# A change to a kernel

A Trainium2 kernel in raw Bass for eight cores. Each change is traced through the code before it is run; then its result is given, and at the end why.

## The inputs

From the reference program:

~~~python
kernel_name = 'mk_seq_postln_d1_jaxref_1024_3ed59e'
def setup_inputs(seed: int = 0):
    np.random.seed(seed)
    _w = jnp.asarray
    def _L0_attn_setup():
        import jax, jax.numpy as jnp
        import numpy as np
        import math
        D_MODEL = 1024
        N_HEADS = 16
        HEAD_DIM = D_MODEL // N_HEADS
        ROT_DIM = min(32, D_MODEL // 4)
        def _xavier(key, fan_in, fan_out):
            lim = math.sqrt(6.0 / (fan_in + fan_out))
            return jax.random.uniform(key, (fan_in, fan_out), jnp.float32, -lim, lim)
        key = jax.random.key(seed)
        ks = jax.random.split(key, 6)
        x = jax.random.normal(ks[0], (2, 2048, D_MODEL), jnp.float32)
        Wq = _xavier(ks[1], D_MODEL, D_MODEL)
        Wk = _xavier(ks[2], D_MODEL, D_MODEL)
        Wv = _xavier(ks[3], D_MODEL, D_MODEL)
        Wr = _xavier(ks[4], D_MODEL, N_HEADS * ROT_DIM)
        Wo = _xavier(ks[5], D_MODEL, D_MODEL)
        z = jnp.zeros((D_MODEL,), jnp.float32)
        zr = jnp.zeros((N_HEADS * ROT_DIM,), jnp.float32)
        return {'x': x, 'Wq': Wq, 'bq': z, 'Wk': Wk, 'bk': z, 'Wv': Wv, 'bv': z, 'Wr': Wr, 'br': zr, 'Wo': Wo, 'bo': z}
    _L0_attn_in = _L0_attn_setup()
    def _L0_ffn_setup():
        import jax, jax.numpy as jnp
        import numpy as np
        B, S, D, O, E, K = (4, 2048, 1024, 1024, 8, 2)
        key = jax.random.key(seed)
        ks = jax.random.split(key, 5)
        scale_in = 1.0 / np.sqrt(D)
        x = jax.random.normal(ks[0], (B, S, D), dtype=jnp.float32)
        gate_w = jax.random.uniform(ks[1], (E, D), jnp.float32, -scale_in, scale_in)
        gate_b = jax.random.uniform(ks[2], (E,), jnp.float32, -scale_in, scale_in)
        expert_w = jax.random.uniform(ks[3], (E, D, O), jnp.float32, -scale_in, scale_in)
        expert_b = jax.random.uniform(ks[4], (E, O), jnp.float32, -scale_in, scale_in)
        return {'x': x, 'gate_w': gate_w, 'gate_b': gate_b, 'expert_w': expert_w, 'expert_b': expert_b}
    _L0_ffn_in = _L0_ffn_setup()
    _d = {
        "L0_attn_x": _L0_attn_in["x"],
        "L0_attn_Wq": _L0_attn_in["Wq"],
        "L0_attn_bq": _L0_attn_in["bq"],
        "L0_attn_Wk": _L0_attn_in["Wk"],
        "L0_attn_bk": _L0_attn_in["bk"],
        "L0_attn_Wv": _L0_attn_in["Wv"],
        "L0_attn_bv": _L0_attn_in["bv"],
        "L0_attn_Wr": _L0_attn_in["Wr"],
        "L0_attn_br": _L0_attn_in["br"],
        "L0_attn_Wo": _L0_attn_in["Wo"],
        "L0_attn_bo": _L0_attn_in["bo"],
        "L0_ffn_gate_w": _L0_ffn_in["gate_w"],
        "L0_ffn_gate_b": _L0_ffn_in["gate_b"],
        "L0_ffn_expert_w": _L0_ffn_in["expert_w"],
        "L0_ffn_expert_b": _L0_ffn_in["expert_b"],
    }
    _x0 = _d["L0_attn_x"]
    _d["L0_attn_x"] = jax.random.normal(jax.random.fold_in(jax.random.key(seed), 1), (4, 4096, 1024), dtype=_x0.dtype)
    del _x0
    return _d
~~~

## The kernel

This version passes the check below. Parts that the changes do not touch are left out, as marked.

~~~python
import math
import numpy as np
from contextlib import ExitStack
import concourse.bass as bass
import concourse.mybir as mybir
from concourse.bass_utils import run_bass_kernel_spmd
F32 = mybir.dt.float32
BF16 = mybir.dt.bfloat16
U32 = mybir.dt.uint32
AF = mybir.ActivationFunctionType
ALU = mybir.AluOpType
AX = mybir.AxisListType
B, S, D = 4, 4096, 1024
H, DH, DR = 16, 64, 32
DC = DH + DR
SCALE = 1.0 / math.sqrt(DC)
E = 8
SQ = S // 2
# ... lines 19 to 21 left out
NTC = SQ // 128
# ... lines 23 to 28 left out
KQV = V1 + VL
NCST = 328
NT = 39
def declare(nc):
# ... lines 33 to 39 left out
    t["out"] = nc.dram_tensor("out", [SQ, D], F32, kind="ExternalOutput")
    t["ks"] = nc.dram_tensor("ks", [D, 2 * S], BF16)
    t["rs"] = nc.dram_tensor("rs", [H * DR, 2 * S], BF16)
    t["qs"] = nc.dram_tensor("qs", [D, 2 * SQ], BF16)
    t["nk"] = nc.dram_tensor("nk", [H, S // 2], BF16)
# ... lines 45 to 51 stand in the diff
    def __init__(self, nc, st):
        self.nc, self.st = nc, st
    def sb(self, name, shape, dt=F32):
        return self.st.enter_context(self.nc.sbuf_tensor(name, shape, dt))
    def ps(self, name, shape):
        return self.st.enter_context(self.nc.psum_tensor(name, shape, F32))
    def sem(self, name):
        return self.st.enter_context(self.nc.semaphore(name))
# ... lines 60 to 63 left out
            "c1024": m.sb("c1024", [128, 1]), "ceps": m.sb("ceps", [128, 1]),
            "czero": m.sb("czero", [128, 1]), "cneg": m.sb("cneg", [128, 1]),
            "cone": m.sb("cone", [128, 1]), "cn30": m.sb("cn30", [128, 1])}
def phase1(nc, t, c, ao, kqv0, s_vst, s_head0):
# ... lines 68 to 71 left out
    with ExitStack() as st:
# ... lines 73 to 105 left out
        s_xh, s_xl = m.sem("s_xh"), m.sem("s_xl")
# ... lines 107 to 126 left out
        def bias(kind, co):
# ... lines 128 to 132 left out
        with nc.Block() as blk:
            @blk.tensor
            def _(e):
# ... lines 136 to 141 left out
                def norms(gt, ic):
                    k = first_ev(gt) + ic
                    kind = chunks(gt)[ic][0]
                    e.wait_ge(s_sq, k + 1)
                    if ic == 0:
                        e.wait_ge(s_em, 3)
                        if gt > 0:
                            e.wait_ge(s_mk, gt)
                    col = ic if kind != "q" else ic - 12
                    em = emat[:, col * 128:col * 128 + 128]
                    sq = sqb[k % 4][:, :]
                    if kind == "k":
                        e.matmul(nk_ps[:, :], em, sq, start=(ic == 0), stop=False).then_inc(s_nk, 1)
                    elif kind == "r":
                        if gt < NQ:
                            if ic == 8 and gt > 0:
                                e.wait_ge(s_nqs, gt)
                            e.matmul(nq_ps[:, :], em, sq, start=(ic == 8), stop=False)
                        e.matmul(nk_ps[:, :], em, sq, start=False, stop=(ic == 11)).then_inc(s_nk, 1)
                    else:
                        mm = e.matmul(nq_ps[:, :], em, sq, start=False, stop=(ic == 19))
                        mm.then_inc(s_nk, 1)
# ... lines 164 to 195 left out
            def _(e):
# ... lines 197 to 214 left out
                for gt in range(NKV):
                    cl = chunks(gt)
                    for (ic, (kind, co)) in enumerate(cl):
# ... lines 218 to 224 left out
                        if kind != "v":
# ... lines 226 to 228 left out
                            e.activation(ev[k % 4][:, 0:512], ps, AF.Identity,
                                         bias=bias(kind, co)).then_inc(s_eh, 1)
                            if k >= 4:
                                e.wait_ge(s_nk, k - 3)
                            e.activation(sqb[k % 4][:, :], ps, AF.Square,
                                         bias=bias(kind, co)).then_inc(s_sq, 1)
# ... lines 235 to 249 left out
            def _(e):
# ... lines 251 to 305 left out
            def _(e):
# ... lines 307 to 380 left out
            def _(e):
# ... lines 382 to 426 left out
def phase2(nc, t, c, ao, kqv0, s_wo, s_a0, s_vst, s_head0):
# ... lines 428 to 432 left out
    with ExitStack() as st:
# ... lines 434 to 441 left out
        rec = m.sb("rec", [128, 8])
# ... lines 443 to 452 left out
        with nc.Block() as blk:
            @blk.sync
            def _(e):
# ... lines 456 to 475 left out
            def _(e):
# ... lines 477 to 534 left out
            def _(e):
# ... lines 536 to 547 left out
                for it in range(NIT):
# ... lines 549 to 553 left out
                    e.activation(p32[it % NP][:, :], sc_ps[it % 2][:, :], AF.Exp,
                                 scale=SCALE).then_inc(s2e, 1)
# ... lines 556 to 563 left out
            def _(e):
                def normalise(bi):
# ... lines 566 to 571 left out
                    t3 = tot[:, :].rearrange("p (q d) -> p q d", q=8, d=DH)
                    e.tensor_add(t3, o3[:, :, 0:DH], o3[:, :, DH + 1:VW]).then_inc(s2nr, 1)
                    e.wait_ge(s2nr, 2 * bi + 2)
                    dst = ao[:, qb * 8 * D:(qb + 1) * 8 * D].rearrange("p (q d) -> p q d", q=8, d=D)
                    r3 = rec[:, :].rearrange("p (q o) -> p q o", q=8, o=1).to_broadcast([128, 8, DH])
                    e.tensor_mul(t3, t3, r3).then_inc(s2nm, 1)
# ... lines 578 to 581 left out
                    e.tensor_add(dst[:, :, hh * DH:hh * DH + DH], t3, b3).then_inc(s2no, 1)
                for it in range(0, NIT, 2):
# ... lines 584 to 595 left out
                    if it == NIT - 12:
                        e.wait_ge(s2ah, 1)
                        e.tensor_sub(a0row[:, D:2 * D], ao[:, 0:D], a0row[:, 0:D]).then_inc(s2al, 1)
# ... lines 599 to 605 stand in the diff
        cst = m.sb("cst_sb", [128, NCST])
        triu = m.sb("triu", [128, 128], BF16)
        wring = m.sb("wring", [128, 4 * 8192], BF16)
        whalf = [kqv0[:, 0:8192], kqv0[:, 8192:16384]] + [wring[:, i * 8192:(i + 1) * 8192] for i in range(4)]
        aT = [kqv0[:, 18432:20480], wring[:, 0:2048], wring[:, 2048:4096]]
# ... lines 611 to 617 left out
        xrow = [m.sb(f"xrow{i}", [128, 2 * D], BF16) for i in range(2)]
        xT2 = kqv0[:, 16384:16384 + 4 * D]
        xT = [xT2[:, i * 2 * D:(i + 1) * 2 * D] for i in range(2)]
        ysb2 = m.sb("ysb", [128, 2 * D])
        ysb = [ysb2[:, i * D:(i + 1) * D] for i in range(2)]
# ... lines 623 to 628 left out
        st6 = [m.sb(f"st6{i}", [128, 16]) for i in range(2)]
# ... lines 630 to 638 left out
        wcmp = ysb2[:, 1280:1280 + 7 * (NT + 1)]
        wexp = m.sb("wexp", [128, NT + 1])
        wsame = m.sb("wsame", [128, NT])
        wrow = m.sb("wrow", [128, NT])
# ... lines 643 to 650 stand in the diff
        tok_i = m.sb("tok_i", [128, NCOL], U32)
# ... lines 652 to 657 stand in the diff
        def inner(x, n, k):
            return x.rearrange("p (t o) -> p t o", t=n, o=1).to_broadcast([128, n, k])
        def outer(x, n, k):
# ... lines 661 to 672 stand in the diff
        s_xq = [m.sem("s_xq0"), m.sem("s_xq1")]
        s_ta = [m.sem(f"s_ta{i}") for i in range(3)]
        s_ht = [m.sem("s_ht0"), m.sem("s_ht1")]
        s_xb, s_ah, s_al, s_y, s_s1 = m.sem("s_xb"), m.sem("s_ah"), m.sem("s_al"), m.sem("s_y"), m.sem("s_s1")
        s_sq, s_ln, s_rc, s_sd, s_h1 = m.sem("s_sq"), m.sem("s_ln"), m.sem("s_rc"), m.sem("s_sd"), m.sem("s_h1")
# ... lines 678 to 706 stand in the diff
                e.dma_start(cst[:, :], t["cst"][:, :]).then_inc(s_cst, 16)
                e.dma_start(gw_f[:, :], t["gw_fm"][:, :]).then_inc(s_cst, 16)
# ... lines 709 to 714 left out
                def turn_attn(tc):
                    e.wait_ge(s_al, tc)
                    if tc >= 3:
                        e.wait_ge(s_y, 2 * tc - 4)
# ... lines 719 to 726 stand in the diff
                                          ).then_inc(s_ht[tc % 2], 16)
                own_rows(0)
# ... lines 729 to 737 left out
                h1_out(NTC - 1)
                e.wait_ge(s_y, 2 * NTC)
# ... lines 740 to 758 stand in the diff
                                         bass.IndirectOffsetOnAxis(ap=widx[:, j:j + 1], axis=0),
                                         bounds_check=wlast, oob_is_err=False
                                         ).then_inc(s_w[2 * b + ot], 16)
                def bias_rows(i):
                    j, b = tile_of(i), buffer_of(i)
                    e.indirect_dma_start(ebt[b][:, :], None, t["eb"][:, :],
                                         bass.IndirectOffsetOnAxis(ap=eidx[:, j:j + 1], axis=0),
                                         bounds_check=elast, oob_is_err=False
# ... lines 767 to 793 stand in the diff
                token_rows(0)
# ... lines 795 to 837 stand in the diff
                    o = ot * 8192 + j * 1024 + hl * 512
                    return kqv0[:, o:o + 512]
# ... lines 840 to 845 left out
                def project(tc):
                    for ot in range(2):
# ... lines 848 to 855 left out
                        split_product(bk[2 + slot % 3][:, :],
                                      lambda j: a[:, j * 128:j * 128 + 128],
                                      lambda j: a[:, D + j * 128:D + j * 128 + 128],
                                      lambda j: wo(ot, 0, j), lambda j: wo(ot, 1, j)).then_inc(s_y, 1)
# ... lines 860 to 878 left out
                e.wait_ge(s_mb, 1)
                e.wait_ge(s_tri, 1)
                e.wait_ge(s_lg, NTC)
# ... lines 882 to 886 left out
                mm.then_inc(s_rk, 1)
                for k in range(32):
                    if k % 16 == 0:
                        e.wait_ge(s_ab, 4 * (k // 16 + 1))
                    mm = e.matmul(bk[6][:, 0:2 * NCOL], amat[:, k, :], bmat[:, k, :],
# ... lines 892 to 899 stand in the diff
                        for j in range(8):
                            o = hl * D + j * 128
                            tp = e.transpose(out[:, j * 128:j * 128 + 128],
                                             xrow[i % 2][:, o:o + 128], c["idb"][:, :])
                        tp.then_inc(sem, 1)
                e.wait_ge(s_tok, 1)
                gather_transposes(0)
                for i in range(NT):
# ... lines 908 to 910 left out
                    for ot in range(2):
# ... lines 912 to 914 left out
                        if ot == 0:
                            e.wait_ge(s_xtl, i + 1)
                            e.wait_ge(s_xth, i + 1)
                        if q >= 4:
                            e.wait_ge(s_ye, q - 3)
                        split_product(bk[q % 4][:, :],
# ... lines 921 to 923 left out
                                      lambda j: w[:, j * 1024 + 512:j * 1024 + 1024]).then_inc(s_ym, 1)
            @blk.scalar
            def _(e):
                def attn_hi(tc):
                    if tc >= 3:
                        e.wait_ge(s_ta[(tc - 2) % 3], a_turned(tc - 2))
                    e.copy(arow[tc % 2][:, 0:D], ao[:, tc * D:(tc + 1) * D]).then_inc(s_ah, 1)
# ... lines 931 to 937 stand in the diff
                e.copy(gw_h[:, :], gw_f[:, :]).then_inc(s_gwh, 1)
                attn_hi(1)
                attn_hi(2)
                for tc in range(NTC):
# ... lines 942 to 946 left out
                    e.activation(sq3, s1b[tc % 2], AF.Square, accum_out=st3[tc % 2][:, 2:3]).then_inc(s_sq, 1)
                    e.wait_ge(s_rc, tc + 1)
                    e.activation(st3[tc % 2][:, 7:8], st3[tc % 2][:, 6:7], AF.Sqrt).then_inc(s_sd, 1)
# ... lines 950 to 980 stand in the diff
                    e.wait_ge(s_ah, tc)
                    e.tensor_sub(arow[tc % 2][:, D:2 * D], ao[:, tc * D:(tc + 1) * D],
                                 arow[tc % 2][:, 0:D]).then_inc(s_al, 1)
                def logits_out(tc):
                    e.wait_ge(s_lgm, tc + 1)
                    e.tensor_add(lg[:, tc * 8:tc * 8 + 8], bk[7][:, 0:8], gb_b[:, :]).then_inc(s_lg, 1)
                def stats(sv, s_step, n):
                    e.tensor_scalar(sv[:, 3:4], sv[:, 0:1], sv[:, 1:2], c["c1024"][:, :], op0=ALU.add,
                                    op1=ALU.mult).then_inc(s_step, 1)
                    e.wait_ge(s_step, n + 1)
                    e.tensor_mul(sv[:, 4:5], sv[:, 3:4], sv[:, 3:4]).then_inc(s_step, 1)
                    e.wait_ge(s_step, n + 2)
                    e.scalar_tensor_tensor(sv[:, 5:6], sv[:, 2:3], c["c1024"][:, :], sv[:, 4:5], op0=ALU.mult,
                                           op1=ALU.subtract).then_inc(s_step, 1)
                    e.wait_ge(s_step, n + 3)
                    e.tensor_add(sv[:, 4:5], sv[:, 5:6], c["ceps"][:, :]).then_inc(s_step, 1)
# ... lines 997 to 1002 left out
                for tc in range(NTC):
                    sv = st3[tc % 2]
                    if tc + 3 < NTC:
                        attn_lo(tc + 3)
                    for ot in range(2):
# ... lines 1008 to 1012 left out
                        e.scalar_tensor_tensor(s1b[tc % 2][:, o], bk[2 + (2 + 2 * tc + ot) % 3][:, :],
                                               c["czero"][:, :], xq[tc % 2][:, o], op0=ALU.add, op1=ALU.add,
                                               accum_out=sv[:, ot:ot + 1]).then_inc(s_s1, 1)
# ... lines 1016 to 1081 left out
                e.tensor_scalar(colf[:, :], slots[:, :], 1.0 / 128.0, -0.498, op0=ALU.mult,
                                op1=ALU.add).then_inc(s_rt, 1)
                e.wait_ge(s_rt, 23)
                e.tensor_scalar(colf[:, :], colf[:, :], 12582912.0, -12582912.0, op0=ALU.add,
                                op1=ALU.add).then_inc(s_rt, 1)
                e.wait_ge(s_rt, 24)
                e.scalar_tensor_tensor(rowf[:, :], colf[:, :], -128.0, slots[:, :], op0=ALU.mult,
                                       op1=ALU.add).then_inc(s_rt, 1)
                e.wait_ge(s_rt, 25)
                for h in range(2):
                    k = slice(16 * h, 16 * h + 16)
                    b = bmat[:, k, :]
                    e.tensor_tensor(amat[:, k, :], outer(IO, 16, 128), inner(rowf[:, k], 16, 128),
                                    ALU.is_equal).then_inc(s_ab, 1)
                    e.tensor_tensor(b[:, :, 0:NCOL], outer(IO[:, 0:NCOL], 16, NCOL), inner(colf[:, k], 16, NCOL),
                                    ALU.is_equal).then_inc(s_ab, 1)
                    e.wait_ge(s_ab, 4 * h + 2)
                    e.tensor_scalar(b[:, :, NCOL:2 * NCOL], b[:, :, 0:NCOL], PI, None,
                                    op0=ALU.mult).then_inc(s_ab, 1)
                    e.wait_ge(s_ab, 4 * h + 3)
                    e.tensor_tensor(b[:, :, 0:NCOL], b[:, :, 0:NCOL], inner(TCV[:, k], 16, NCOL),
# ... lines 1103 to 1141 stand in the diff
                    if ot == 0:
# ... lines 1143 to 1195 stand in the diff
    with ExitStack() as g:
        c = consts(nc, g)
        with ExitStack() as p:
            m = Mem(nc, p)
            ao = m.sb("ao", [128, NTC * D])
            kqv0 = m.sb("kqv0", [128, KQV], BF16)
# ... lines 1202 to 1206 left out
def constants():
    p = np.arange(128, dtype=np.float32)[:, None]
    own = np.where(np.isin(np.arange(NT), (12, 24)), 0, 4096)
# ... lines 1210 to 1216 stand in the diff
    ws = {k: np.ascontiguousarray(np.asarray(v, dtype=np.float32))
          for (k, v) in inputs.items() if k != "L0_attn_x"}
    ident = np.eye(128, dtype=np.float32)
    b_fm = np.ascontiguousarray(np.concatenate(
# ... lines 1221 to 1226 left out
    for core in range(8):
        b, half = core // 2, core % 2
        own = xs[b, half * SQ:(half + 1) * SQ]
# ... lines 1230 to 1241 left out
    for core in range(8):
# ... lines 1243 to 1245 left out
~~~

## The check

Each version is built for the chip and then run in the instruction-level simulator with its race detector on. The run must end, and the outputs must be finite and agree with the reference within bounds. A version can fail by a data race, a semaphore race, a deadlock, NaN or inf, wrong values, a read of memory that it has not written, or a refusal by the build. The simulator fills memory that was never written with NaN and refuses most reads of bytes that still belong to an earlier tile.

## Change 1, to the kernel above

~~~diff
--- before.py
+++ after.py
@@ -45,7 +45,8 @@
     t["nq"] = nc.dram_tensor("nq", [H, SQ], BF16)
     t["vscr"] = nc.dram_tensor("vscr", [128, H, VL], BF16)
     t["wsp"] = [nc.dram_tensor(f"wsp{i}", [(E + 1) * 128, 8 * D], BF16) for i in range(2)]
-    t["h1s"] = nc.dram_tensor("h1s", [SQ, 2 * D], BF16)
+    t["h1s"] = nc.dram_tensor("h1s", [SQ, D], F32)
+    t["rec"] = nc.dram_tensor("recd", [128 * 33, 4], F32)
     t["ysc"] = nc.dram_tensor("ysc", [NT * 128, D], F32)
     return t
 class Mem:
@@ -599,7 +600,7 @@
                 normalise(H * NB - 1)
 def phase34(nc, t, c, ao, kqv0, s_wo, s_a0):
     START = (0, 12, 24)
-    FIRST = 35 * 128
+    SHIFT = (32, 35)
     NCOL = NT
     with ExitStack() as st:
         m = Mem(nc, st)
@@ -643,8 +644,13 @@
         widx = m.sb("widx", [128, NT], U32)
         eidx = m.sb("eidx", [128, NT], U32)
         slots = m.sb("slots", [128, 32])
-        slot_i = m.sb("slot_i", [128, 32], U32)
-        late_i = m.sb("late_i", [128, 32], U32)
+        recs = m.sb("recs", [128, 33 * 4])
+        rect = m.sb("rect", [128, NT * 4])
+        recu, rectu = recs[:, :].bitcast(U32), rect[:, :].bitcast(U32)
+        ridx = m.sb("ridx", [128, NCOL], U32)
+        ordf = m.sb("ordf", [128, 128])
+        place = m.sb("place", [128, 32])
+        nlate = m.sb("nlate", [128, 48])
         colf = m.sb("colf", [128, 32])
         rowf = m.sb("rowf", [128, 32])
         tokf = m.sb("tokf", [128, NCOL])
@@ -652,6 +658,10 @@
         gts = m.sb("gts", [128, 48])
         amat = xT2.rearrange("p (k r) -> p k r", k=32, r=128)
         bmat = ysb2[:, :].bitcast(BF16)[:, 0:32 * 2 * NCOL].rearrange("p (k r) -> p k r", k=32, r=2 * NCOL)
+        xf = [ao[:, i * D:(i + 1) * D] for i in range(5)]
+        prow = [ao[:, (5 + i) * D:(6 + i) * D] for i in range(2)]
+        zo = [ao[:, (7 + i) * D:(8 + i) * D] for i in range(3)]
+        junk = ao[:, 10 * D:11 * D]
         bk = [m.ps(f"bank{i}", [128, 512]) for i in range(8)]
         def t3(x, n=16):
             return x.rearrange("p (t e) -> p t e", t=n)
@@ -661,12 +671,16 @@
             return x.rearrange("p (o e) -> p o e", o=1, e=k).to_broadcast([128, n, k])
         IO, W8, J128, LT = cst[:, 0:128], cst[:, 128:136], cst[:, 136:152], cst[:, 152:216]
         IOX, OWN, PI, TCV = cst[:, 216:256], cst[:, 256:295], cst[:, 295:296], cst[:, 296:328]
+        order = sorted(range(NT), key=lambda j: 3 * j - SHIFT[0] * (j >= START[1]) - SHIFT[1] * (j >= START[2]))
         def tile_of(i):
-            return START[i % 3] + i // 3 if i < 36 else i
+            return order[i]
         def buffer_of(i):
-            return i % 3 if i < 36 else 2
+            return min(order[i] // 12, 2)
         def turn_of(i):
-            return i // 3 if i < 36 else i - 24
+            return order[i] - START[buffer_of(i)]
+        def follower(i):
+            j = order[i] + 1
+            return None if j >= NT or j in START else order.index(j)
         s_cst, s_tri = m.sem("s_cst"), m.sem("s_tri")
         s_gwh, s_gwl = m.sem("s_gwh"), m.sem("s_gwl")
         s_bo = m.sem("s_bo")
@@ -678,29 +692,32 @@
         s_hi, s_lo = m.sem("s_hi"), m.sem("s_lo")
         s_hd = [m.sem("s_hd0"), m.sem("s_hd1")]
         s_lgm, s_lg = m.sem("s_lgm"), m.sem("s_lg")
-        s_rt, s_mb, s_rk, s_wx, s_sl, s_ab, s_tb, s_tok = (
-            m.sem("s_rt"), m.sem("s_mb"), m.sem("s_rk"), m.sem("s_wx"), m.sem("s_sl"), m.sem("s_ab"),
+        s_rt, s_mb, s_rk, s_wx, s_rec, s_ab, s_tb, s_tok = (
+            m.sem("s_rt"), m.sem("s_mb"), m.sem("s_rk"), m.sem("s_wx"), m.sem("s_rec"), m.sem("s_ab"),
             m.sem("s_tb"), m.sem("s_tok"))
         s_gd, s_gx, s_g = m.sem("s_gd"), m.sem("s_gx"), m.sem("s_g")
-        s_xr = [m.sem(f"s_xr{i}") for i in range(2)]
-        s_pre, s_nm, s_cm = m.sem("s_pre"), m.sem("s_nm"), m.sem("s_cm")
+        s_xr = [m.sem(f"s_xr{i}") for i in range(4)]
+        s_xh, s_xl, s_rd = m.sem("s_xh"), m.sem("s_xl"), m.sem("s_rd")
+        s_pre, s_nm = m.sem("s_pre"), m.sem("s_nm")
         s_w = [m.sem(f"s_w{i}") for i in range(6)]
         s_eb = [m.sem(f"s_eb{i}") for i in range(3)]
         s_xp, s_lq, s_xth, s_xtl = m.sem("s_xp"), m.sem("s_lq"), m.sem("s_xth"), m.sem("s_xtl")
         s_ym, s_ye = m.sem("s_ym"), m.sem("s_ye")
         s_yd = [m.sem(f"s_yd{i}") for i in range(2)]
-        s_yg = [m.sem(f"s_yg{i}") for i in range(12)]
+        s_rg = [m.sem("s_rg0"), m.sem("s_rg1")]
+        s_pg = [m.sem("s_pg0"), m.sem("s_pg1")]
+        s_od = [m.sem(f"s_od{i}") for i in range(3)]
         s_ca, s_cb, s_cq, s_cl, s_cr, s_cs, s_co = (
             m.sem("s_ca"), m.sem("s_cb"), m.sem("s_cq"), m.sem("s_cl"), m.sem("s_cr"), m.sem("s_cs"),
             m.sem("s_co"))
-        s_cd = [m.sem(f"s_cd{i}") for i in range(12)]
-        y1 = [kqv0[:, i * 2048:(i + 1) * 2048].bitcast(F32) for i in range(8)] + [
-            wring[:, i * 2048:(i + 1) * 2048].bitcast(F32) for i in range(8, 12)]
-        y2 = [wring[:, i * 2048:(i + 1) * 2048].bitcast(F32) for i in list(range(8)) + list(range(12, 16))]
         def a_turned(tc):
             return 16 * (tc // 3 + (tc % 3 > 0))
         def y_landed(n):
             return 16 * (n // 2 + 1)
+        def pair_landed(n):
+            return 16 * ((n + 1) // 2)
+        def out_landed(n):
+            return 16 * ((n + 2) // 3)
         with nc.Block() as blk:
             @blk.sync
             def _(e):
@@ -719,8 +736,10 @@
                     e.dma_start_transpose(aT[tc % 3].rearrange("p (j t) -> p j t", j=16, t=128), arow[tc % 2]
                                           ).then_inc(s_ta[tc % 3], 16)
                 def h1_out(tc):
+                    e.wait_ge(s_h1, tc + 1)
+                    e.dma_start(t["h1s"][tc * 128:(tc + 1) * 128, :], ao[:, tc * D:(tc + 1) * D]
+                                ).then_inc(s_hd[tc % 2], 16)
                     e.wait_ge(s_lo, tc + 1)
-                    e.dma_start(t["h1s"][tc * 128:(tc + 1) * 128, :], xrow[tc % 2][:, :]).then_inc(s_hd[tc % 2], 16)
                     if tc >= 2:
                         e.wait_ge(s_lgm, tc - 1)
                     e.dma_start_transpose(hT[tc % 2].rearrange("p (j t) -> p j t", j=16, t=128), xrow[tc % 2][:, :]
@@ -740,19 +759,15 @@
                 for ot in range(2):
                     e.dma_start(whalf[ot], t["wsp"][ot][0:128, :]).then_inc(s_pre, 16)
                 e.dma_start(ebt[0][:, :], t["eb"][0:1, :].to_broadcast([128, D])).then_inc(s_pre, 16)
-                for i in range(NT):
-                    j = tile_of(i)
+                e.wait_ge(s_rec, 10)
+                e.dma_start(t["rec"].rearrange("(p v) c -> p (v c)", p=128, v=33), recs[:, :]).then_inc(s_rd, 16)
+                for i in range(NT - 1):
                     e.wait_ge(s_ye, 2 * i + 2)
-                    e.dma_start(t["ysc"][j * 128:(j + 1) * 128, :], ysb[i % 2]).then_inc(s_yd[i % 2], 16)
-                for tc in range(NTC):
-                    e.wait_ge(s_co, tc + 1)
-                    e.dma_start(t["out"][tc * 128:(tc + 1) * 128, :], y1[tc % 12]).then_inc(s_cd[tc % 12], 16)
-                for i in range(12):
-                    e.wait_ge(s_cd[i], 32 if i < NTC - 12 else 16)
+                    e.dma_start(t["ysc"][i * 128:(i + 1) * 128, :], ysb[i % 2]).then_inc(s_yd[i % 2], 16)
             @blk.gpsimd
             def _(e):
                 wlast, elast = e.to_reg(E * 128 - 1), e.to_reg(E - 1)
-                early, ylast = e.to_reg(FIRST - 1), e.to_reg(NT * 128 - 1)
+                ylast, olast = e.to_reg(NT * 128 - 1), e.to_reg(SQ - 1)
                 def weight_half(i, ot):
                     j, b = tile_of(i), buffer_of(i)
                     e.indirect_dma_start(whalf[2 * b + ot], None, t["wsp"][ot][:, :],
@@ -767,27 +782,42 @@
                                          ).then_inc(s_eb[b], 16)
                 def token_rows(n):
                     j = tile_of(n)
-                    e.indirect_dma_start(xrow[n % 2][:, :], None, t["h1s"][:, :],
+                    if n >= 4:
+                        e.wait_ge(s_xl, n - 3)
+                    if n >= 6:
+                        e.wait_ge(s_ca, n - 5)
+                    e.indirect_dma_start(xf[n % 5], None, t["h1s"][:, :],
                                          bass.IndirectOffsetOnAxis(ap=tok_i[:, j:j + 1], axis=0)
-                                         ).then_inc(s_xr[n % 2], 16)
+                                         ).then_inc(s_xr[n % 4], 16)
+                def record_rows(n):
+                    j = tile_of(n)
+                    e.indirect_dma_start(rect[:, 4 * n:4 * n + 4], None, t["rec"][:, :],
+                                         bass.IndirectOffsetOnAxis(ap=ridx[:, j:j + 1], axis=0)
+                                         ).then_inc(s_rg[n % 2], 16)
+                def other_rows(n):
+                    e.wait_ge(s_rg[n % 2], pair_landed(n))
+                    e.wait_ge(s_yd[(n - 1) % 2], y_landed(n - 1))
+                    if n >= 2:
+                        e.wait_ge(s_yd[n % 2], y_landed(n - 2))
+                    if n >= 3:
+                        e.wait_ge(s_cb, 2 * (n - 2))
+                    e.indirect_dma_start(prow[n % 2], None, t["ysc"][0:n * 128, :],
+                                         bass.IndirectOffsetOnAxis(ap=rectu[:, 4 * n:4 * n + 1], axis=0),
+                                         bounds_check=ylast, oob_is_err=False).then_inc(s_pg[n % 2], 16)
+                def out_rows(n):
+                    e.wait_ge(s_co, n)
+                    if n >= 2:
+                        e.wait_ge(s_od[(n - 1) % 3], out_landed(n - 1))
+                    e.indirect_dma_start(t["out"][:, :],
+                                         bass.IndirectOffsetOnAxis(ap=rectu[:, 4 * n + 1:4 * n + 2], axis=0),
+                                         zo[n % 3], None, bounds_check=olast, oob_is_err=False
+                                         ).then_inc(s_od[n % 3], 16)
                 e.wait_ge(s_cst, 48)
                 e.tensor_scalar(triu[:, :], IO, PI, None, op0=ALU.is_gt).then_inc(s_tri, 1)
                 e.wait_ge(s_bo, 16)
                 for tc in range(NTC):
                     e.wait_ge(s_xq[tc % 2], 16 * (tc // 2 + 1))
                     e.tensor_add(xq[tc % 2], xq[tc % 2], bo_b).then_inc(s_xb, 1)
-                def choice_rows(tc, idx, last, rows):
-                    for (k, dst) in ((0, y1), (1, y2)):
-                        e.indirect_dma_start(dst[tc % 12], None, t["ysc"][0:rows, :],
-                                             bass.IndirectOffsetOnAxis(
-                                                 ap=idx[:, 2 * tc + k:2 * tc + k + 1], axis=0),
-                                             bounds_check=last, oob_is_err=False).then_inc(s_yg[tc % 12], 16)
-                def next_weights(i):
-                    for ot in range(2):
-                        e.wait_ge(s_ym, 2 * i - 5 + ot)
-                        weight_half(i, ot)
-                    e.wait_ge(s_ye, 2 * i - 4)
-                    bias_rows(i)
                 e.wait_ge(s_hd[0], 16 * (NTC // 2))
                 e.wait_ge(s_hd[1], 16 * (NTC // 2))
                 e.wait_ge(s_tok, 1)
@@ -795,43 +825,34 @@
                 token_rows(1)
                 e.wait_ge(s_wx, 2)
                 e.wait_ge(s_pre, 48)
-                for i in range(3):
-                    if i == 2:
-                        e.wait_ge(s_lq, 1)
+                for i in (0, 2, 3):
+                    if i == 3:
                         token_rows(2)
                     weight_half(i, 0)
                     weight_half(i, 1)
                     bias_rows(i)
-                for i in range(NT - 3):
-                    e.wait_ge(s_lq, i + 2)
-                    token_rows(i + 3)
-                    if i < 33:
-                        next_weights(i + 3)
-                e.wait_ge(s_sl, 2)
-                e.wait_ge(s_yd[0], y_landed(34))
-                e.wait_ge(s_yd[1], y_landed(33))
-                tc = 0
-                for i in (36, 37, 38):
-                    e.wait_ge(s_ym, 2 * i - 1)
-                    weight_half(i, 0)
-                    for _ in range(2 + i % 2):
-                        choice_rows(tc, slot_i, early, FIRST)
-                        tc += 1
-                    e.wait_ge(s_ym, 2 * i)
-                    weight_half(i, 1)
-                    e.wait_ge(s_ye, 2 * i)
-                    bias_rows(i)
-                choice_rows(tc, slot_i, early, FIRST)
-                for n in range(NT - 2, NT):
-                    e.wait_ge(s_yd[n % 2], y_landed(n))
-                for tc in range(8):
-                    e.wait_ge(s_yg[tc], 32)
-                    choice_rows(tc, late_i, ylast, NT * 128)
-                for tc in range(8, NTC):
-                    if tc >= 12:
-                        e.wait_ge(s_cd[tc % 12], 16)
-                        e.wait_ge(s_cb, 2 * (tc - 11))
-                    choice_rows(tc, slot_i, ylast, NT * 128)
+                e.wait_ge(s_tok, 2)
+                e.wait_ge(s_rd, 16)
+                for i in range(NT):
+                    if i + 3 < NT:
+                        token_rows(i + 3)
+                    if i + 1 < NT:
+                        record_rows(i + 1)
+                    if follower(i) is not None:
+                        e.wait_ge(s_ym, 2 * i + 1)
+                        weight_half(follower(i), 0)
+                    if i >= 1:
+                        other_rows(i)
+                    if follower(i) is not None:
+                        e.wait_ge(s_ym, 2 * i + 2)
+                        weight_half(follower(i), 1)
+                        e.wait_ge(s_ye, 2 * i + 2)
+                        bias_rows(follower(i))
+                    if i >= 2:
+                        out_rows(i - 1)
+                out_rows(NT - 1)
+                for n in (NT - 3, NT - 2, NT - 1):
+                    e.wait_ge(s_od[n % 3], out_landed(n))
             @blk.tensor
             def _(e):
                 def wo(ot, hl, j):
@@ -892,8 +913,8 @@
                                   start=(k == 0), stop=(k == 31))
                 mm.then_inc(s_tb, 1)
                 def gather_transposes(i):
-                    e.wait_ge(s_xr[i % 2], 16 * (i // 2 + 1))
-                    for (hl, sem, done) in ((0, s_xp, s_xth), (1, s_lq, s_xtl)):
+                    for (hl, have, sem, done) in ((0, s_xh, s_xp, s_xth), (1, s_xl, s_lq, s_xtl)):
+                        e.wait_ge(have, i + 1)
                         if i >= 2:
                             e.wait_ge(done, i - 1)
                         out = bk[4 + 2 * hl + i % 2][:, :].bitcast(BF16)
@@ -931,7 +952,6 @@
                 def h1_hi(tc):
                     e.wait_ge(s_h1, tc + 1)
                     if tc >= 2:
-                        e.wait_ge(s_hd[tc % 2], 16 * (tc // 2))
                         e.wait_ge(s_ht[tc % 2], 16 * (tc // 2))
                     e.copy(xrow[tc % 2][:, 0:D], ao[:, tc * D:(tc + 1) * D]).then_inc(s_hi, 1)
                 e.wait_ge(s_cst, 48)
@@ -950,31 +970,38 @@
                     h1_hi(tc)
                 e.wait_ge(s_gd, 1)
                 e.activation(ex[:, 0:16], mx[:, 48:64], AF.Exp).then_inc(s_gx, 1)
-                for i in range(NT):
+                def x_hi(i):
+                    e.wait_ge(s_xr[i % 4], 16 * (i // 4 + 1))
+                    if i >= 2:
+                        e.wait_ge(s_xp, i - 1)
+                    e.copy(xrow[i % 2][:, 0:D], xf[i % 5]).then_inc(s_xh, 1)
+                def x_turned(i):
                     e.wait_ge(s_xp, i + 1)
                     if i >= 2:
                         e.wait_ge(s_ym, 2 * i - 2)
                     e.copy(xT[i % 2][:, 0:D], bk[4 + i % 2][:, :].bitcast(BF16)).then_inc(s_xth, 1)
-                def norms(pr):
-                    sv = st6[pr % 2]
-                    e.wait_ge(s_nm, pr + 1)
-                    for k in range(2):
-                        y = y1[(2 * pr + k) % 12]
-                        e.activation(y, y, AF.Identity, scale=sv[:, 12 + k:13 + k], bias=sv[:, 10 + k:11 + k]
-                                     ).then_inc(s_co, 1)
-                for pr in range(NTC // 2):
-                    sv = st6[pr % 2]
-                    for k in range(2):
-                        tc = 2 * pr + k
-                        e.wait_ge(s_cb, 2 * tc + 2)
-                        if tc >= 1:
-                            e.wait_ge(s_cq, tc)
-                        e.activation(ysb[0], y1[tc % 12], AF.Square, accum_out=sv[:, 4 + k:5 + k]).then_inc(s_cq, 1)
-                    if pr >= 1:
-                        norms(pr - 1)
-                    e.wait_ge(s_cr, pr + 1)
-                    e.activation(sv[:, 14:16], sv[:, 10:12], AF.Sqrt, bias=c["ceps"][:, :]).then_inc(s_cs, 1)
-                norms(NTC // 2 - 1)
+                    e.wait_ge(s_lq, i + 1)
+                    e.copy(xT[i % 2][:, D:2 * D], bk[6 + i % 2][:, :].bitcast(BF16)).then_inc(s_xtl, 1)
+                def finish(n):
+                    sv, z = st6[n % 2], zo[n % 3]
+                    e.wait_ge(s_cb, 2 * n)
+                    if n >= 2:
+                        e.wait_ge(s_cq, n - 1)
+                    e.activation(junk, z, AF.Square, accum_out=sv[:, 2:3]).then_inc(s_cq, 1)
+                    e.wait_ge(s_cr, n)
+                    e.activation(sv[:, 7:8], sv[:, 5:6], AF.Sqrt, bias=c["ceps"][:, :]).then_inc(s_cs, 1)
+                    e.wait_ge(s_nm, n)
+                    e.activation(z, z, AF.Identity, scale=sv[:, 8:9], bias=sv[:, 9:10]).then_inc(s_co, 1)
+                x_hi(0)
+                x_hi(1)
+                x_turned(0)
+                for i in range(NT + 1):
+                    if i + 1 < NT:
+                        x_turned(i + 1)
+                    if i + 2 < NT:
+                        x_hi(i + 2)
+                    if i >= 2:
+                        finish(i - 1)
             @blk.vector
             def _(e):
                 def attn_lo(tc):
@@ -1103,39 +1130,84 @@
                                     ALU.mult).then_inc(s_ab, 1)
                 e.wait_ge(s_tb, 1)
                 e.tensor_copy(tokf[:, :], bk[6][:, NCOL:2 * NCOL]).then_inc(s_rt, 1)
-                e.wait_ge(s_rt, 26)
-                e.scalar_tensor_tensor(tok_i[:, :], bk[6][:, 0:NCOL], 128.0, tokf[:, :], op0=ALU.mult,
+                e.tensor_scalar(wsame[:, :], bk[6][:, 0:NCOL], 0.49, -0.49, op0=ALU.mult,
+                                op1=ALU.add).then_inc(s_rt, 1)
+                e.wait_ge(s_rt, 27)
+                e.tensor_scalar(wsame[:, :], wsame[:, :], 12582912.0, -12582912.0, op0=ALU.add,
+                                op1=ALU.add).then_inc(s_rt, 1)
+                e.wait_ge(s_rt, 28)
+                e.scalar_tensor_tensor(tok_i[:, :], wsame[:, :], 128.0, tokf[:, :], op0=ALU.mult,
+                                       op1=ALU.add).then_inc(s_tok, 1)
+                e.scalar_tensor_tensor(ridx[:, :], tokf[:, :], 33.0, bk[6][:, 0:NCOL], op0=ALU.mult,
                                        op1=ALU.add).then_inc(s_tok, 1)
                 e.tensor_tensor(t3(wcmp, NT + 1), outer(end[:, 0:7], NT + 1, 7), inner(IOX, NT + 1, 7),
                                 ALU.is_le).then_inc(s_rt, 1)
-                e.wait_ge(s_rt, 27)
+                e.wait_ge(s_rt, 29)
                 e.tensor_reduce(wexp[:, :], t3(wcmp, NT + 1), AX.X, ALU.add).then_inc(s_rt, 1)
-                e.wait_ge(s_rt, 28)
+                e.wait_ge(s_rt, 30)
+                e.wait_ge(s_tok, 1)
                 cur, prev = wexp[:, 1:NT + 1], wexp[:, 0:NT]
                 e.tensor_tensor(wsame[:, :], cur, prev, ALU.is_equal).then_inc(s_rt, 1)
                 e.tensor_scalar(wrow[:, :], cur, 128.0, PI, op0=ALU.mult, op1=ALU.add).then_inc(s_rt, 1)
-                e.wait_ge(s_rt, 30)
+                e.wait_ge(s_rt, 32)
                 e.tensor_mul(wsame[:, :], wsame[:, :], OWN).then_inc(s_rt, 1)
-                e.wait_ge(s_rt, 31)
+                e.wait_ge(s_rt, 33)
                 e.tensor_add(widx[:, :], wrow[:, :], wsame[:, :]).then_inc(s_wx, 1)
                 e.tensor_add(eidx[:, :], cur, wsame[:, :]).then_inc(s_wx, 1)
-                e.tensor_copy(slot_i[:, :], slots[:, :]).then_inc(s_sl, 1)
-                e.tensor_scalar(rowf[:, :], slots[:, :], float(FIRST), 8192.0, op0=ALU.is_lt,
-                                op1=ALU.mult).then_inc(s_rt, 1)
-                e.wait_ge(s_rt, 32)
-                e.tensor_add(late_i[:, :], slots[:, :], rowf[:, :]).then_inc(s_sl, 1)
+                def x_lo(i):
+                    e.wait_ge(s_xr[i % 4], 16 * (i // 4 + 1))
+                    e.wait_ge(s_xh, i + 1)
+                    if i >= 2:
+                        e.wait_ge(s_lq, i - 1)
+                    e.tensor_sub(xrow[i % 2][:, D:2 * D], xf[i % 5], xrow[i % 2][:, 0:D]).then_inc(s_xl, 1)
                 g1, g2, den = gts[:, 0:16], gts[:, 16:32], mx[:, 32:48]
                 e.wait_ge(s_gx, 1)
                 e.tensor_scalar(den, ex[:, 0:16], 1.0, None, op0=ALU.add).then_inc(s_rt, 1)
-                e.wait_ge(s_rt, 33)
+                e.wait_ge(s_rt, 34)
                 e.reciprocal(g1, den).then_inc(s_rt, 1)
-                e.wait_ge(s_rt, 34)
+                e.wait_ge(s_rt, 35)
                 e.tensor_mul(g2, g1, ex[:, 0:16]).then_inc(s_g, 1)
-                def x_lo(i):
-                    e.wait_ge(s_lq, i + 1)
-                    if i >= 2:
-                        e.wait_ge(s_ym, 2 * i - 2)
-                    e.tensor_copy(xT[i % 2][:, D:2 * D], bk[6 + i % 2][:, :].bitcast(BF16)).then_inc(s_xtl, 1)
+                x_lo(0)
+                x_lo(1)
+                late = 8192.0
+                e.tensor_scalar(ordf[:, 0:32], colf[:, :], float(START[1]), float(SHIFT[0]), op0=ALU.is_ge,
+                                op1=ALU.mult).then_inc(s_rt, 1)
+                e.tensor_scalar(ordf[:, 32:64], colf[:, :], float(START[2]), float(SHIFT[1]), op0=ALU.is_ge,
+                                op1=ALU.mult).then_inc(s_rt, 1)
+                e.tensor_scalar(nlate[:, 32:48], J128, PI, None, op0=ALU.add).then_inc(s_rt, 1)
+                e.tensor_scalar(ordf[:, 64:96], colf[:, :], NT - 4.5, 2.0, op0=ALU.max, op1=ALU.mult).then_inc(s_rt, 1)
+                e.tensor_scalar(ordf[:, 96:128], colf[:, :], START[2] - 1.0, None, op0=ALU.is_equal).then_inc(s_rt, 1)
+                e.tensor_scalar(recu[:, 0:2], IO[:, 0:2], 0.0, late, op0=ALU.mult, op1=ALU.add).then_inc(s_rec, 1)
+                e.tensor_scalar(recs[:, 2:4], IO[:, 0:2], 0.0, None, op0=ALU.mult).then_inc(s_rec, 1)
+                e.wait_ge(s_rt, 40)
+                on = ordf[:, 0:32]
+                e.scalar_tensor_tensor(on, colf[:, :], 3.0, on, op0=ALU.mult, op1=ALU.subtract).then_inc(s_rt, 1)
+                e.wait_ge(s_rt, 41)
+                e.tensor_sub(on, on, ordf[:, 32:64]).then_inc(s_rt, 1)
+                e.wait_ge(s_rt, 42)
+                e.tensor_scalar(on, on, -2.0, 0.0, op0=ALU.add, op1=ALU.max).then_inc(s_rt, 1)
+                e.wait_ge(s_rt, 43)
+                e.scalar_tensor_tensor(on, on, 2 * NT - 9.0, ordf[:, 64:96], op0=ALU.add,
+                                       op1=ALU.subtract).then_inc(s_rt, 1)
+                e.wait_ge(s_rt, 44)
+                e.tensor_sub(on, on, ordf[:, 96:128]).then_inc(s_rt, 1)
+                e.wait_ge(s_rt, 45)
+                e.scalar_tensor_tensor(place[:, :], on, 128.0, rowf[:, :], op0=ALU.mult, op1=ALU.add).then_inc(s_rt, 1)
+                pl3 = t3(place[:, :])
+                at = t3(ordf[:, 0:32])
+                e.tensor_tensor(t3(nlate[:, 0:16]), at[:, :, 0:1], at[:, :, 1:2], ALU.is_lt).then_inc(s_rt, 1)
+                e.tensor_tensor(t3(nlate[:, 16:32]), at[:, :, 0:1], at[:, :, 1:2], ALU.is_gt).then_inc(s_rt, 1)
+                e.wait_ge(s_rt, 48)
+                e.wait_ge(s_g, 1)
+                ru, rf = t3(recu[:, 4:132]), t3(recs[:, 4:132])
+                for k in range(2):
+                    n, o = t3(nlate[:, 16 * k:16 * k + 16]), 4 * k
+                    e.scalar_tensor_tensor(ru[:, :, o:o + 1], n, late, pl3[:, :, 1 - k:2 - k], op0=ALU.mult,
+                                           op1=ALU.add).then_inc(s_rec, 1)
+                    e.scalar_tensor_tensor(ru[:, :, o + 1:o + 2], n, late, t3(nlate[:, 32:48]), op0=ALU.mult,
+                                           op1=ALU.add).then_inc(s_rec, 1)
+                    e.tensor_copy(rf[:, :, o + 2:o + 3], t3((g1, g2)[k])).then_inc(s_rec, 1)
+                    e.tensor_copy(rf[:, :, o + 3:o + 4], t3((g2, g1)[k])).then_inc(s_rec, 1)
                 def y_out(i, ot):
                     q, o, b = 2 * i + ot, slice(ot * 512, ot * 512 + 512), buffer_of(i)
                     e.wait_ge(s_ym, q + 1)
@@ -1143,53 +1215,53 @@
                         e.wait_ge(s_eb[b], 16 * (turn_of(i) + 1))
                         if i >= 2:
                             e.wait_ge(s_yd[i % 2], y_landed(i - 2))
+                        if i >= 3:
+                            e.wait_ge(s_ca, i - 2)
                     e.tensor_add(ysb[i % 2][:, o], bk[q % 4][:, :], ebt[b][:, o]).then_inc(s_ye, 1)
-                x_lo(0)
-                for i in range(NT):
-                    if i + 1 < NT:
-                        x_lo(i + 1)
-                    y_out(i, 0)
-                    y_out(i, 1)
-                def combine(tc):
-                    sv, k, p = st6[tc // 2 % 2], tc % 2, tc % 12
-                    e.wait_ge(s_yg[p], 64 if tc < 8 else 32 if tc < 12 else 96)
-                    e.scalar_tensor_tensor(y1[p], y1[p], g1[:, tc:tc + 1], ao[:, tc * D:(tc + 1) * D],
+                def combine(n):
+                    sv, z = st6[n % 2], zo[n % 3]
+                    e.wait_ge(s_ye, 2 * n + 2)
+                    e.wait_ge(s_rg[n % 2], pair_landed(n))
+                    if n >= 4:
+                        e.wait_ge(s_od[n % 3], out_landed(n - 3))
+                    e.scalar_tensor_tensor(z, ysb[n % 2], rect[:, 4 * n + 2:4 * n + 3], xf[n % 5],
                                            op0=ALU.mult, op1=ALU.add).then_inc(s_ca, 1)
-                    e.wait_ge(s_ca, tc + 1)
+                    e.wait_ge(s_pg[n % 2], pair_landed(n))
+                    e.wait_ge(s_ca, n)
+                    if n >= 3:
+                        e.wait_ge(s_co, n - 2)
                     for ot in range(2):
                         o = slice(ot * 512, ot * 512 + 512)
-                        e.scalar_tensor_tensor(y1[p][:, o], y2[p][:, o], g2[:, tc:tc + 1], y1[p][:, o],
+                        e.scalar_tensor_tensor(z[:, o], prow[n % 2][:, o], rect[:, 4 * n + 3:4 * n + 4], z[:, o],
                                                op0=ALU.mult, op1=ALU.add,
-                                               accum_out=sv[:, 2 * ot + k:2 * ot + k + 1]).then_inc(s_cb, 1)
-                def spread(pr):
-                    sv = st6[pr % 2]
-                    e.wait_ge(s_cs, pr + 1)
-                    e.reciprocal(sv[:, 12:14], sv[:, 14:16]).then_inc(s_cl, 1)
-                    e.wait_ge(s_cl, 3 * pr + 3)
-                    e.scalar_tensor_tensor(sv[:, 10:12], sv[:, 6:8], c["cneg"][:, :], sv[:, 12:14], op0=ALU.mult,
+                                               accum_out=sv[:, ot:ot + 1]).then_inc(s_cb, 1)
+                    e.wait_ge(s_cb, 2 * n)
+                    e.tensor_scalar(sv[:, 3:4], sv[:, 0:1], sv[:, 1:2], c["c1024"][:, :], op0=ALU.add,
+                                    op1=ALU.mult).then_inc(s_cl, 1)
+                    e.wait_ge(s_cl, 3 * n - 2)
+                    e.tensor_mul(sv[:, 4:5], sv[:, 3:4], sv[:, 3:4]).then_inc(s_cl, 1)
+                    e.wait_ge(s_cl, 3 * n - 1)
+                    e.wait_ge(s_cq, n)
+                    e.scalar_tensor_tensor(sv[:, 5:6], sv[:, 2:3], c["c1024"][:, :], sv[:, 4:5], op0=ALU.mult,
+                                           op1=ALU.subtract).then_inc(s_cr, 1)
+                def spread(n):
+                    sv = st6[n % 2]
+                    e.wait_ge(s_cs, n)
+                    e.reciprocal(sv[:, 8:9], sv[:, 7:8]).then_inc(s_cl, 1)
+                    e.wait_ge(s_cl, 3 * n)
+                    e.scalar_tensor_tensor(sv[:, 9:10], sv[:, 3:4], c["cneg"][:, :], sv[:, 8:9], op0=ALU.mult,
                                            op1=ALU.mult).then_inc(s_nm, 1)
-                e.wait_ge(s_g, 1)
-                combine(0)
-                combine(1)
-                for pr in range(NTC // 2):
-                    sv = st6[pr % 2]
-                    if pr >= 1:
-                        spread(pr - 1)
-                    if 2 * pr + 2 < NTC:
-                        combine(2 * pr + 2)
-                        combine(2 * pr + 3)
-                    e.wait_ge(s_cb, 4 * pr + 4)
-                    e.scalar_tensor_tensor(sv[:, 6:8], sv[:, 0:2], c["cone"][:, :], sv[:, 2:4], op0=ALU.mult,
-                                           op1=ALU.add).then_inc(s_cl, 1)
-                    e.wait_ge(s_cl, 3 * pr + 1)
-                    e.tensor_scalar(sv[:, 6:8], sv[:, 6:8], 1.0 / 1024.0, None, op0=ALU.mult).then_inc(s_cm, 1)
-                    e.wait_ge(s_cm, pr + 1)
-                    e.tensor_mul(sv[:, 8:10], sv[:, 6:8], sv[:, 6:8]).then_inc(s_cl, 1)
-                    e.wait_ge(s_cl, 3 * pr + 2)
-                    e.wait_ge(s_cq, 2 * pr + 2)
-                    e.scalar_tensor_tensor(sv[:, 10:12], sv[:, 4:6], c["c1024"][:, :], sv[:, 8:10], op0=ALU.mult,
-                                           op1=ALU.subtract).then_inc(s_cr, 1)
-                spread(NTC // 2 - 1)
+                for i in range(NT + 1):
+                    if i + 2 < NT:
+                        x_lo(i + 2)
+                    if i < NT:
+                        y_out(i, 0)
+                    if i >= 2:
+                        combine(i - 1)
+                    if i < NT:
+                        y_out(i, 1)
+                    if i >= 2:
+                        spread(i - 1)
 def build():
     nc = bass.Bass("TRN2", target_bir_lowering=False)
     t = declare(nc)
@@ -1210,7 +1282,7 @@
     rows = [np.arange(128), 8 - np.arange(8), 128 * np.arange(16),
             np.tril(np.ones((8, 8)), -1).reshape(-1), np.arange(-1, NT), own]
     left = np.concatenate([np.broadcast_to(r, (128, len(r))) for r in rows], axis=1)
-    tcv = np.broadcast_to(np.repeat(np.arange(16), 2), (128, 32))
+    tcv = np.broadcast_to(np.arange(1, 33), (128, 32))
     return np.ascontiguousarray(np.concatenate([left, p, tcv], axis=1).astype(np.float32))
 def kernel(**inputs):
     xs = np.ascontiguousarray(np.asarray(inputs["L0_attn_x"], dtype=np.float32))
~~~

### Trace

1. The hunks, in order.
- declare: `h1s` becomes [SQ, D] F32; new DRAM `recd` [4224, 4].
- phase34 head: `FIRST` becomes `SHIFT = (32, 35)`; new `recs`, `rect`, `ridx`, `ordf`, `place`, `nlate`.
- `xf[0..4]`, `prow[0..1]`, `zo[0..2]`, `junk` alias tiles 0 to 10 of `ao`.
- New `order`, `follower`; new semaphores `s_rec`, `s_xr[4]`, `s_xh`, `s_xl`, `s_rd`, `s_rg`, `s_pg`, `s_od`.
- Sync: `h1_out` stores `ao`; `recs` goes to DRAM; `ysc` is stored by position, i up to 37.
- GpSimd: `token_rows`, `record_rows`, `other_rows`, scatter `out_rows`, new loop.
- Tensor: transposes wait on `s_xh`, `s_xl`.
- Scalar: `s_hd` wait dropped in `h1_hi`; new `x_hi`, `x_turned`, `finish`.
- Vector: `tok_i`, `ridx`, records, `x_lo`, `combine`, `spread`.
- `tcv` becomes 1..32.

2. `order`. Keys are 3j for j<12, 3j-32 for 12..23 (4, 7, ..., 37), 3j-67 from 24 (5, 8, ..., 47). Sorted: 0, 1, 12, 24, 2, 13, 25, ... Positions 2 and 3 start buffers 1 and 2, matching `for i in (0, 2, 3)`. Tile 11 sits at 31, then 22, 34, 23, 35 at 32 to 35, and 36 to 38 at their own index. Vector formula, on = max(key-2, 0) + 69 - 2·max(col, 34.5) - (col==23): tile 1 gives 1, tile 12 gives 2, tile 22 gives 32, tile 34 gives 33, tile 23 gives 35-1 = 34, tile 35 gives 36-1 = 35, tile 38 gives 45-7 = 38. These agree. `s_eb[b]` counts one increment per turn, as `turn_of(i) + 1` expects.

3. Counts on `s_rt`: 25 before `tokf`; 26, 27, 28 through the rounding; 29 to 33 through `wsame`; 34, 35 for gates; five more to 40; 41 to 45; `place` and two `nlate` to 48. Every wait equals the running total. `s_rec` is 2+8 = 10. The tile index: 0.49·v-0.49 for v=1, 2 gives 0, 0.49, both round to 0; v=3 gives 0.98; v=31, 32 give 14.7, 15.19, both 15; empty v=0 rounds to 0. `ridx` = 33p+v, with record 0 holding 8192 for both indices, beyond both bounds.

4. Does position 0 need a combine? The loop combines n = 1..38 only. A choice at position 0 would be late only if its partner sat earlier; two experts of a token use different tiles, so position 0 is always early. Closed by `is_lt`/`is_gt`.

5. Are skipped rows of `prow` initialised? They alias `ao` tiles 5 and 6, which hold finite h1. Early and empty rows compute finite values, and their scatter is dropped by `bounds_check=olast`. Overwriting `ao` is ordered: GpSimd waits `s_hd[0]`, `s_hd[1]` at 128, and `s_tok` follows `s_tb` and `s_lg`, behind the `hT` transposes. `zo` is first written in `combine(1)` after `s_rg`, which comes from a GpSimd DMA issued after those waits; `junk` follows via `s_cb`.

6. DMA semaphores with two transfers in flight. The Trainium skill, "DMA: Bandwidth & Descriptors", says a wait on a shared semaphore can be filled by a later DMA's early increments.
- `s_xr[n % 4]`: `token_rows(n)` waits `s_xl >= n-3`, so `x_lo(n-4)` has passed its wait, and it waited `s_xh`, so `x_hi(n-4)` too. Closed.
- `s_pg`: `other_rows(n)` waits `s_cb >= 2(n-2)`, behind `combine(n-2)`'s wait. Closed.
- `s_od`: `out_rows(n)` waits `s_co >= n`, behind `combine(n)`, which waited `s_od` for n-3. Closed.
- `s_yd[i % 2]`: store i+2 needs `y_out(i+2)`, which waited `y_landed(i)`. GpSimd's waits in `other_rows(n)` concern stores n-1 and n-2. Store n may already be landing on `s_yd[n % 2]` when GpSimd waits for `y_landed(n-2)`, but it was issued only after store n-2 completed. Store n+1 needs `y_out(n+1, 0)`, which waited for store n-1. No value is ambiguous.

7. `s_rg[n % 2]`. `record_rows(i+1)` is issued in trip i with no wait of its own. Is `record_rows(i-1)`, on the same semaphore, complete by then? Trip i-1 ran `other_rows(i-1)`, whose first line is `e.wait_ge(s_rg[n % 2], pair_landed(n))`. For n=1: value 16 on `s_rg[1]`, awaited in trip 1; `record_rows(3)` is issued in trip 2. n=2: `pair_landed(2)` = 16 on `s_rg[0]`, first use there since record 0 is never fetched. n=38: 16·19, the nineteenth even one. Completion is ordered. Vector's wait in `combine(n)` may meet a larger value, yet record n landed before n+2 was issued.

8. `xf[n % 5]` reuse: the previous owner is n-5, read by `x_hi`, `x_lo` and `combine(n-5)`, whose first op raises `s_ca` to n-5. n=5 has no combine(0). Closed by `wait_ge(s_ca, n - 5)`. `xrow` halves: `x_hi(i)` waits `s_xp >= i-1`; `x_lo(i-2)` also reads the hi half. Does `x_hi(i)` follow it? `x_turned(i-1)` precedes it on ScalarE and waits `s_lq >= i`, which follows `s_xl >= i`. For i=2, `x_turned(1)` waits `s_lq >= 2`. Closed.

9. `ysb` reuse: `y_out(i, 0)` waits `s_ca >= i-2` for i≥3. `ysb2` earlier held `bmat` and `wcmp`; those are behind `s_tb` and `s_rt`. `st6[n % 2]`: `s_co >= n-2` precedes the accumulator writes; the Square of `finish(n)` waits `s_cb >= 2n`. `s_cl`: 3n-2, 3n-1, 3n per tile in the order combine, spread. The `ysc` gather reads rows 0:n·128, stores up to n-1, both parities awaited; `bounds_check=ylast` exceeds that slice, but valid partners lie below n·128 and 8192+ is dropped.

10. Deadlock? Vector trip i: `x_lo(i+2)` needs `s_xr`, `s_xh >= i+3`, `s_lq >= i+1`. ScalarE trip i: `x_turned(i+1)` needs `s_ym >= 2i` and transposes i+1, then `x_hi(i+2)`, then `finish(i-1)`, which needs vector trip i. `token_rows(i+2)` comes in GpSimd trip i-1, needing `s_xl >= i-1` and `s_ca >= i-3`. `combine(i-1)` needs `other_rows(i-1)` in the same trip, after `s_ym >= 2i-1` and store i-2. GpSimd trip i-1 then waits `s_ye >= 2i` (vector trip i-1) and `s_co >= i-2` (vector trip i-1). All point backwards. Start: tile at position 1 needs weights from trip 0, after `s_ym >= 1`; PE's place for `gather_transposes(i+1)` and its weight waits are left out. Transposes 1 need only `x_hi(1)`, `x_lo(1)`, already available. Trip 0's `token_rows(3)` and `s_rd` depend on vector's records after `x_lo(1)`, with no matmul needed. Tail, position 35→36→37→38 in buffer 2: weights follow `s_ym`, while `x_lo(38)` in vector trip 36 needs `token_rows(38)` from trip 35. No cycle.

11. Remaining reads. `wsame` rewrite waits `s_tok >= 1`. `tok_i` then `ridx` increment in order on one engine. `token_rows(2)` overwrites `xf[2]` with no reader pending. `out` scatters are chained through `s_od[(n-1) % 3]`. PSUM banks 4 to 7: both copies now on ScalarE; `x_turned(0)` reads bank 6 after PE's transpose, but PE waits only `s_tok >= 1` before `gather_transposes(0)`, while `ridx` reads `bk[6]` at `s_tok` 2. The lo transpose waits `s_xl >= 1`, raised by `x_lo(0)`, later on VectorE and behind `wait_ge(s_rt, 29)`, an increment after `ridx` on the same in-order engine. Closed. Each vector op takes one PSUM input. Space: y buffers were aliases; growth is about 2 KiB per partition and a total cannot be formed.

12. Forecast. No fault certain from the printed lines. The riskiest new access is the bank 6 write by the lo transpose against the `ridx` read, closed by `e.wait_ge(have, i + 1)` on `s_xl`; next the whole-prefix `ysc` gather, closed by both `s_yd` waits. A pass is expected.

Verdict before the run: it passes the check (chance of passing: 66 in 100).

### Result

The version passed the check.

## Why change 1 passed

A near version failed with a semaphore race:

~~~text
SemaphoreRace: The program ends on core 0 but no engine of the core is ordered after these semaphore increments. Wait for each on core 0 before the program ends (a plain Pool drain also waits for Pool's own DMAs):
  semaphore $225 s_yd0: SP (I-41630) (incremented it to 320)
~~~

From that version to this one:

~~~diff
--- before.py
+++ after.py
@@ -762,5 +762,5 @@
                 e.wait_ge(s_rec, 10)
                 e.dma_start(t["rec"].rearrange("(p v) c -> p (v c)", p=128, v=33), recs[:, :]).then_inc(s_rd, 16)
-                for i in range(NT):
+                for i in range(NT - 1):
                     e.wait_ge(s_ye, 2 * i + 2)
                     e.dma_start(t["ysc"][i * 128:(i + 1) * 128, :], ysb[i % 2]).then_inc(s_yd[i % 2], 16)
~~~

The most fragile place is the end of the sync engine's store loop, `for i in range(NT - 1)`. It stores `ysb` to `ysc` for positions 0 to 37, 19 stores per semaphore, so `s_yd[0]` and `s_yd[1]` both end at 304. GpSimd's `other_rows(38)` waits `y_landed(37)` = 304 on `s_yd[1]` and `y_landed(36)` = 304 on `s_yd[0]`, so every store's completion is awaited. Position 38 needs no store: it is the last position, no tile gathers it as a partner, the widest gather reads `t["ysc"][0:n * 128, :]` with n = 38, and `combine(38)` reads `ysb[0]` directly.

The near version ran `range(NT)`. That adds a twentieth store on `s_yd[0]`, which takes it to 20 × 16 = 320, the value the message gives for `s_yd0` on SP (I-41630). The highest wait on `s_yd[0]`, in `y_out` and `other_rows`, is 304. The old tail `e.wait_ge(s_yd[n % 2], y_landed(n))` for `range(NT - 2, NT)` covered that store before the change, and this change removes it. The other last DMAs meet it; the scatters are closed by the final `s_od` waits. Behaviour on the chip: not run.

The trace in hindsight. Steps 6 and 9 carried the forecast, showing that the `s_yd` waits cover what the gathers read. No step checked that the last increments are awaited before the program ends, the risk the near version shows; step 1 only noted "i up to 37".

Step 11 is right in "both copies now on ScalarE": the hi copy in `x_turned` was already on ScalarE, and the lo copy moved there from VectorE.

Step 10 rested on left-out PE lines (weight waits, place of `gather_transposes(i+1)`); step 11 could not form the space total. The run settles deadlock and the bank 6 order for the simulator only.

To carry over. When a change removes a tail of waits or alters a DMA loop's bound, compute each DMA semaphore's final value and find an engine that is ordered after that increment before the program ends, as by a wait for exactly that value or, for Pool's own DMAs, a plain Pool drain. A store that nothing reads still needs an engine ordered after its increment, or has to go.
